# Spreading the background events (row maxima, transposed maxima, value and query/key pieces) over the units of each head group by estimated work

A Trainium2 kernel in raw Bass, reviewed for correctness before it was run.

## The reference

~~~python
import numpy as np
import jax
import jax.numpy as jnp
def _softmax(x, axis=-1):
    return jax.nn.softmax(x, axis=axis)
def _gelu(x):
    return jax.nn.gelu(x, approximate=True)
def _silu(x):
    return jax.nn.silu(x)
def _sigmoid(x):
    return jax.nn.sigmoid(x)
def _layernorm(x, axis=-1, eps=1e-05):
    m = jnp.mean(x, axis=axis, keepdims=True)
    v = jnp.var(x, axis=axis, keepdims=True)
    return (x - m) / jnp.sqrt(v + eps)
def _scatter_add(tgt, idx, src, axis=0):
    return tgt.at[idx].add(src)
def _segment_sum(src, seg, n):
    return jax.ops.segment_sum(src, seg, n)
kernel_name = 'mk_sandwich_d1_jaxref_r4_fad10a'
def setup_inputs(seed: int=0):
    np.random.seed(seed)
    _w = jnp.asarray
    def _L0_attn_setup():
        import jax, jax.numpy as jnp
        import numpy as np
        N_EMBD = 256
        N_HEAD = 16
        HEAD_DIM = N_EMBD // N_HEAD
        LATENT_DIM = N_EMBD // 2
        B, T = (4, 512)
        key = jax.random.key(seed)
        ks = jax.random.split(key, 5)
        def init(k, fan_in, fan_out):
            bound = 1.0 / np.sqrt(fan_in)
            return jax.random.uniform(k, (fan_in, fan_out), jnp.float32, -bound, bound)
        return {'x': jax.random.normal(ks[0], (B, T, N_EMBD), jnp.float32), 'Wc_down': init(ks[1], N_EMBD, LATENT_DIM), 'Wq_up': init(ks[2], LATENT_DIM, N_EMBD), 'Wkv_up': init(ks[3], LATENT_DIM, 2 * HEAD_DIM), 'Wc_proj': init(ks[4], N_EMBD, N_EMBD)}
    _L0_attn_in = _L0_attn_setup()
    def _L0_ffn_setup():
        import jax, jax.numpy as jnp
        import numpy as np
        E = 8
        D = 256
        F = 1024
        S, B = (512, 2)
        LN_EPS = 1e-05
        def _moe_forward(input_features, centroids, ln_g, ln_b, W1, b1, W2, b2):
            s, b, d = input_features.shape
            x = jnp.swapaxes(input_features, 0, 1).reshape(-1, d)
            logits = x.astype(jnp.float32) @ centroids.astype(jnp.float32).T
            assign = jnp.argmax(logits, axis=-1)
            onehot = jax.nn.one_hot(assign, E, dtype=x.dtype)
            disp = jnp.einsum('te,td->etd', onehot, x)
            mu = disp.mean(-1, keepdims=True)
            var = disp.var(-1, keepdims=True)
            xn = (disp - mu) * jax.lax.rsqrt(var + LN_EPS)
            xn = xn * ln_g[:, None, :] + ln_b[:, None, :]
            h = jax.nn.relu(jnp.einsum('etd,edf->etf', xn, W1) + b1[:, None, :])
            y = jnp.einsum('etf,efd->etd', h, W2) + b2[:, None, :]
            y = disp + y
            out = jnp.einsum('te,etd->td', onehot, y)
            return jnp.swapaxes(out.reshape(b, s, d), 0, 1)
        key = jax.random.key(seed)
        ks = jax.random.split(key, 8)
        scale_in = 1.0 / np.sqrt(D)
        scale_ff = 1.0 / np.sqrt(F)
        return {'input_features': jax.random.normal(ks[0], (S, B, D), dtype=jnp.float32), 'centroids': jax.random.normal(ks[1], (E, D), dtype=jnp.float32) * scale_in, 'ln_g': jnp.ones((E, D), dtype=jnp.float32), 'ln_b': jnp.zeros((E, D), dtype=jnp.float32), 'W1': jax.random.normal(ks[2], (E, D, F), dtype=jnp.float32) * scale_in, 'b1': jax.random.normal(ks[3], (E, F), dtype=jnp.float32) * 0.01, 'W2': jax.random.normal(ks[4], (E, F, D), dtype=jnp.float32) * scale_ff, 'b2': jax.random.normal(ks[5], (E, D), dtype=jnp.float32) * 0.01}
    _L0_ffn_in = _L0_ffn_setup()
    _d = {'L0_attn_x': _L0_attn_in['x'], 'L0_attn_Wc_down': _L0_attn_in['Wc_down'], 'L0_attn_Wq_up': _L0_attn_in['Wq_up'], 'L0_attn_Wkv_up': _L0_attn_in['Wkv_up'], 'L0_attn_Wc_proj': _L0_attn_in['Wc_proj'], 'L0_ffn_centroids': _L0_ffn_in['centroids'], 'L0_ffn_ln_g': _L0_ffn_in['ln_g'], 'L0_ffn_ln_b': _L0_ffn_in['ln_b'], 'L0_ffn_W1': _L0_ffn_in['W1'], 'L0_ffn_b1': _L0_ffn_in['b1'], 'L0_ffn_W2': _L0_ffn_in['W2'], 'L0_ffn_b2': _L0_ffn_in['b2']}
    _x0 = _d['L0_attn_x']
    _d['L0_attn_x'] = jax.random.normal(jax.random.fold_in(jax.random.key(seed), 1), (4, 1024, 256), dtype=_x0.dtype)
    del _x0
    return _d
def reference(L0_attn_x, L0_attn_Wc_down, L0_attn_Wq_up, L0_attn_Wkv_up, L0_attn_Wc_proj, L0_ffn_centroids, L0_ffn_ln_g, L0_ffn_ln_b, L0_ffn_W1, L0_ffn_b1, L0_ffn_W2, L0_ffn_b2):
    def _L0_attn_ref(x, Wc_down, Wq_up, Wkv_up, Wc_proj):
        import jax, jax.numpy as jnp
        import numpy as np
        N_EMBD = 256
        N_HEAD = 16
        HEAD_DIM = N_EMBD // N_HEAD
        LATENT_DIM = N_EMBD // 2
        B, T = (4, 512)
        Bsz, Tlen, C = x.shape
        latent = x @ Wc_down
        q = (latent @ Wq_up).reshape(Bsz, Tlen, N_HEAD, HEAD_DIM)
        kv = latent @ Wkv_up
        k, v = (kv[..., :HEAD_DIM], kv[..., HEAD_DIM:])
        scale = 1.0 / np.sqrt(HEAD_DIM)
        att = jnp.einsum('bthd,bsd->bhts', q, k) * scale
        causal = jnp.tril(jnp.ones((Tlen, Tlen), dtype=bool))
        att = jnp.where(causal[None, None], att, -jnp.inf)
        att = jax.nn.softmax(att, axis=-1)
        y = jnp.einsum('bhts,bsd->bthd', att, v).reshape(Bsz, Tlen, C)
        return y @ Wc_proj
    def _L0_ffn_ref(input_features, centroids, ln_g, ln_b, W1, b1, W2, b2):
        import jax, jax.numpy as jnp
        import numpy as np
        E = 8
        D = 256
        F = 1024
        S, B = (512, 2)
        LN_EPS = 1e-05
        def _moe_forward(input_features, centroids, ln_g, ln_b, W1, b1, W2, b2):
            s, b, d = input_features.shape
            x = jnp.swapaxes(input_features, 0, 1).reshape(-1, d)
            logits = x.astype(jnp.float32) @ centroids.astype(jnp.float32).T
            assign = jnp.argmax(logits, axis=-1)
            onehot = jax.nn.one_hot(assign, E, dtype=x.dtype)
            disp = jnp.einsum('te,td->etd', onehot, x)
            mu = disp.mean(-1, keepdims=True)
            var = disp.var(-1, keepdims=True)
            xn = (disp - mu) * jax.lax.rsqrt(var + LN_EPS)
            xn = xn * ln_g[:, None, :] + ln_b[:, None, :]
            h = jax.nn.relu(jnp.einsum('etd,edf->etf', xn, W1) + b1[:, None, :])
            y = jnp.einsum('etf,efd->etd', h, W2) + b2[:, None, :]
            y = disp + y
            out = jnp.einsum('te,etd->td', onehot, y)
            return jnp.swapaxes(out.reshape(b, s, d), 0, 1)
        return _moe_forward(input_features, centroids, ln_g, ln_b, W1, b1, W2, b2)
    x = L0_attn_x
    x = x + _layernorm(_L0_attn_ref(_layernorm(x, axis=-1), L0_attn_Wc_down, L0_attn_Wq_up, L0_attn_Wkv_up, L0_attn_Wc_proj), axis=-1)
    x = x + _layernorm(_L0_ffn_ref(_layernorm(x, axis=-1), L0_ffn_centroids, L0_ffn_ln_g, L0_ffn_ln_b, L0_ffn_W1, L0_ffn_b1, L0_ffn_W2, L0_ffn_b2), axis=-1)
    return x
_drawn_inputs = setup_inputs
def setup_inputs(seed=0):
    import zlib
    import numpy as np
    out = dict(_drawn_inputs(seed))
    spreads = {'L0_ffn_ln_g': (1.0, 0.2), 'L0_ffn_ln_b': (0.0, 0.311)}
    factors = {'L0_ffn_b1': 22.597, 'L0_ffn_b2': 8.0}
    for name, (base, spread) in spreads.items():
        noise = np.random.default_rng([zlib.crc32(name.encode()), seed]).standard_normal(out[name].shape)
        drawn = base * np.exp(spread * noise) if base else spread * noise
        out[name] = jnp.asarray(drawn.astype(out[name].dtype))
    for name, factor in factors.items():
        out[name] = (out[name] * factor).astype(out[name].dtype)
    return out
~~~

## The kernel before

This version passed the check below.

Parts that the change does not touch are left out, as marked.

~~~python
from contextlib import ExitStack
import concourse.bass as bass
import concourse.mybir as mybir
F32 = mybir.dt.float32
BF16 = mybir.dt.bfloat16
I32 = mybir.dt.int32
U32 = mybir.dt.uint32
ALU = mybir.AluOpType
ACT = mybir.ActivationFunctionType
AX = mybir.AxisListType.X
ds = bass.ds
P = 128
B, T, D = 4, 1024, 256
NTOK = B * T
NT = NTOK // P
TB = T // P
NH, HD = 16, 16
LAT = D // 2
GH = 4
NG = NH // GH
NQ = 512
QC = T // NQ
DC = D // P
EPS = 1e-5
SCALE = 1.0 / HD ** 0.5
LOWEST = -3.0e38
E, F = 8, 1024
FC = F // P
NPAR = 2 * DC + FC
NS = NT + E - 1
QPART = (0, 0, 0, 1, 1, 2)
KPART = (0, 1, 2, 0, 1, 0)
NR = len(QPART) * HD
KR = NR + 3
NB = B * NG
LATE = E - 2
QT = 4
RX = 4
OBT = 8
STEPS = [(c, j, max(0, j - c * (NQ // P)) * P) for c in range(QC) for j in range((c + 1) * (NQ // P))]
DIAG = [s for s, (c, j, off) in enumerate(STEPS) if j >= c * (NQ // P)]
LAST = len(STEPS) - 1
C0 = NQ // P - 1
PER = [max(1, NQ // (NQ - off) // 2 * 2) if NQ - off <= NQ // 2 else 1 for _, _, off in STEPS]
UNITS = [[tuple(range(h, h + per)) for h in range(0, GH, per)] for per in PER]
UNIT_AT = [sum(len(u) for u in UNITS[:s]) for s in range(len(STEPS) + 1)]
NU = UNIT_AT[-1]
RB = 4
RING = 4
STB = 3
SUMS = {0: (10,), 1: (11,), 3: (0,), 4: (1, 2), 5: (3,), 7: (4,), 8: (5,), 9: (6,), 10: (7,), 11: (8, 9)}
def unit_of(bank, s):
    w = NQ - STEPS[s][2]
    return bank[:, 0:PER[s] * w].rearrange("p (h q) -> p h q", h=PER[s])
BW = NQ // P
MS = GH * BW
def max_units(c):
    rows = [(h, i) for h in range(GH) for i in range(c * BW, (c + 1) * BW)]
    whole = [(h, i, k, NQ, (k + 1) * BW == i + 1) for h, i in rows for k in range((i + 1) // BW)]
    rests = [(h, i, (i + 1) // BW, (i + 1) % BW * P, True) for h, i in rows if (i + 1) % BW]
    pairs = []
    while rests:
        one = rests.pop(0)
        mate = next(k for k, two in enumerate(rests) if two[3] == NQ - one[3])
        pairs.append([one, rests.pop(mate)])
    return [[m] for m in whole] + pairs
SETS = [max_units(c) for c in range(QC)]
MAXES = SETS[0] + SETS[1]
NM = len(MAXES)
SET_FIRST = [0, len(SETS[0])]
SET_LAST = [len(SETS[0]) - 1, NM - 1]
M_STEPS = 4
FIRST = ("q00", "k", "q01", "q10", "q11")
FIRST_AT = {2: ("q00",), 3: ("k", "q01"), 4: ("q10", "q11")}
PIECES = {"q00": (0, 2), "q01": (0, 6), "k": (1, 3), "q10": (2, 2), "q11": (2, 6)}
ORDER = list(PIECES)
VALUES_AT = (1, 8)
KEYS_AT = (1, 9)
def piece_no(b, name):
    return (b - 1) * len(ORDER) + ORDER.index(name)
def rows_of(name):
    return 2 * QC * HD if name == "k" else P
LEAD = 38
EARLY = 22
MLAT = 5
def schedule():
    cols = [0.0]
    for n in range(NB):
        for s, (_, _, off) in enumerate(STEPS):
            for heads in UNITS[s]:
                cols.append(cols[-1] + len(heads) * (NQ - off) / NQ)
    c0 = cols[UNIT_AT[C0 + 1]]
    def reached(x):
        return EARLY + x * (c0 + LEAD - EARLY) / c0 if x < c0 else x + LEAD
    marks = []
    for r in range(NB):
        for n in range(NM):
            marks.append((NM * r + n, ("max", r, n)))
        for c in range(QC):
            marks.append((NM * r + SET_LAST[c] + MLAT + 0.5, ("m", r, c)))
    marks.append((SET_LAST[0] + 0.3, ("values", 0, None)))
    for b in range(1, B):
        for name, (g, s) in PIECES.items():
            marks.append((reached(cols[NU * (NG * (b - 1) + g) + UNIT_AT[s]]) + 0.2, ("piece", b, name)))
        g, s = VALUES_AT
        marks.append((reached(cols[NU * (NG * (b - 1) + g) + UNIT_AT[s]]) + 0.2, ("values", b, None)))
    marks.sort(key=lambda m: m[0])
    events = [e for _, e in marks]
    at = [sum(v < reached(x) for v, _ in marks) for x in cols]
    return events, at
EVENTS, EVENT_AT = schedule()
FOLD_AT = 6
DONE = []
for event in range(len(EVENTS)):
    if EVENTS[event][0] != "piece":
        DONE.append(event)
    if event and EVENTS[event - 1][0] == "piece":
        DONE.append(event - 1)
DONE_AT = [DONE.index(event) + 1 for event in range(len(EVENTS))]
def beyond(t, start):
    return not isinstance(t, int) or t > start
def inside(t, end):
    return not isinstance(t, int) or t < end
def past(eng, sem, n):
    if beyond(n, 0):
        eng.wait_ge(sem, n)
def alone(eng, spare):
    eng.sem_inc(spare, 1)
def build(nc, x, Wc_down, Wq_up, Wkv_up, Wc_proj, centroids, ln_g, ln_b, W1, b1, W2, b2, out):
    nc.disable_value_cache = True
    with ExitStack() as ctx:
        sb = lambda name, shape, dt=F32: ctx.enter_context(nc.sbuf_tensor(name, shape, dt))
        sem = lambda name: ctx.enter_context(nc.semaphore(name))
        x1_rows = nc.dram_tensor("x1_rows", (NTOK, D), F32, kind="Internal").ap()
        W1s = sb("W1s", [P, DC, E * F])
        ident = sb("ident", [P, P])
        identb = sb("identb", [P, P], BF16)
        eps = sb("eps", [P, 1])
        IDX = sb("IDX", [P, NS], I32)
        EX = sb("EX", [P, NS], I32)
        spare = sem("spare")
        w1_in = sem("w1_in")
        w2_in = sem("w2_in")
        w1_v = W1.rearrange("e (c p) f -> e p c f", p=P)
        w2_v = W2.rearrange("e (c p) d -> e p c d", p=P)
        Y = sb("Y", [P, NT * D])
        LT = sb("LT", [P, NTOK])
        LX = sb("LX", [P, NT, E])
        Wpx = sb("Wpx", [P, DC, D + E])
        xr_in = [sem(f"xr_in{k}") for k in range(RX)]
        xv = x.rearrange("b (i p) d -> p (b i) d", p=P)
        W2s = sb("W2s", [P, E, FC * D])
        PT = sb("PT", [P, NPAR, E])
        causal = sb("causal", [P, NQ])
        thirds = sb("thirds", [P, (2 * T + 3 * NQ) // 2])
        lg = causal[:, 0:NT * E].rearrange("p (t e) -> p t e", e=E)
        G = thirds[0:E, 0:NPAR * P]
        below = sb("below", [P, P], BF16)
        ones = sb("ones", [P, P], BF16)
        ints = sb("ints", [P, P], I32)
        intp = sb("intp", [P, 1], I32)
        eps2 = sb("eps2", [P, 1])
        first_x = [sem(f"first_x{t}") for t in range(8)]
        idx_ready = sem("idx_ready")
        attention(nc, eps, eps2, spare, xv, Wc_down, Wq_up, Wkv_up, Wc_proj, centroids, ident, identb, Y, W1s, w1_v, w1_in,
                  W2s, w2_v, w2_in, LT, LX, Wpx, xr_in, x1_rows, causal, thirds, lg, G, (ln_g, ln_b, b1),
                  (below, ones, ints, intp), IDX, EX, PT, first_x, idx_ready)
        experts(nc, spare, b2, ident, eps, eps2, Y, W1s, w1_in, W2s, w2_in, x1_rows, LT, IDX, EX, PT, first_x, out)
def load_w2(sp, W2s, w2_v, w2_in, e):
    sp.dma_start(W2s[:, e, :].rearrange("p (c d) -> p c d", c=FC), w2_v[e]).then_inc(w2_in, 16)
def gather_first(pool, Y, x1_rows, IDX, first_x, t):
    pool.indirect_dma_start(out=Y[:, t * D:(t + 1) * D], out_offset=None, in_=x1_rows[:, :],
                            in_offset=bass.IndirectOffsetOnAxis(ap=IDX[:, t:t + 1], axis=0),
                            bounds_check=NTOK - 1, oob_is_err=False).then_inc(first_x[t], 16)
def rows_in(LT, k):
    return LT[:, k * QT * D:(k + 1) * QT * D].rearrange("p (i d) -> p i d", d=D)
def attention(nc, eps, eps2, spare, xv, Wc_down, Wq_up, Wkv_up, Wc_proj, centroids, ident, identb, Y, W1s, w1_v, w1_in,
              W2s, w2_v, w2_in, LT, LX, Wpx, xr_in, x1_rows, causal, thirds, lg, G, params, masks, IDX, EX, PT, first_x,
              idx_ready):
    below, ones, ints, intp = masks
    with ExitStack() as ctx:
        sb = lambda name, shape, dt=F32: ctx.enter_context(nc.sbuf_tensor(name, shape, dt))
        sem = lambda name: ctx.enter_context(nc.semaphore(name))
        psum = lambda name, shape, dt=F32: ctx.enter_context(nc.psum_tensor(name, shape, dt))
        Wq = sb("Wq", [P, D])
        WqT = sb("WqT", [P, NG, HD, GH])
        Wkv = sb("Wkv", [P, 2 * HD])
        Q = W2s[:, 0:4, :].rearrange("p e f -> p (e f)").bitcast(BF16)\
            .rearrange("p (g c h q) -> p g c h q", g=NG, c=QC, h=GH)
        room_kv = sb("room_kv", [P, 4 * NQ])
        K = [room_kv[:, k * T // 2:(k + 1) * T // 2].bitcast(BF16) for k in range(2)]
        V = [room_kv[:, T + k * 2 * TB * HD:T + (k + 1) * 2 * TB * HD].rearrange("p (j d u) -> p j d u", j=TB, u=2)
             for k in range(2)]
        T3 = thirds[:, 0:T].bitcast(BF16).rearrange("p (n t) -> p n t", n=2)
        T1, T2 = (W2s[:, E - 1, k * T:(k + 1) * T].bitcast(BF16).rearrange("p (n t) -> p n t", n=2) for k in range(2))
        K1, K2, K3 = (thirds[0:2 * QC * HD, T + k * NQ // 2:T + (k + 1) * NQ // 2].bitcast(BF16) for k in range(3))
        R1 = sb("R1", [P, NQ])
        MP = [sb(f"MP{k}", [P, QC + 1, MS]) for k in range(2)]
        mx = sb("mx", [P, MS])
        mr = sb("mr", [P, 2, MS])
        NMX = [sb(f"NMX{c}", [P, 3, MS], BF16) for c in range(QC)]
        MT = [sb(f"MT{c}", [3 * MS, P], BF16) for c in range(QC)]
        junk = room_kv[:, 3 * NQ:4 * NQ].bitcast(BF16).rearrange("p (k q) -> p k q", k=2)
        masks_made = sem("masks_made")
        w_in = sem("w_in")
        wq_turned = sem("wq_turned")
        ones_set = sem("ones_set")
        eps_set = sem("eps_set")
        k_in = sem("k_in")
        q_in = [sem(f"q_in{g}") for g in range(NG)]
        def parts(name):
            if name == "k":
                return [t[:, :] for t in (K1, K2, K3)]
            c = int(name[-1])
            return [t[:, int(name[1]), c * NQ:(c + 1) * NQ] for t in (T1, T2, T3)]
        def weights(name):
            half = 2 * int(name[1])
            return WqT[:, half:half + 2, :, :].rearrange("p g d h -> p (g d h)")
        def piece(pe, b, name, bank):
            if name == "k":
                for c in range(QC):
                    last = pe.matmul(bank[2 * c * HD:2 * (c + 1) * HD, :], Wkv[:, :],
                                     LT[:, b * T + c * NQ:b * T + (c + 1) * NQ], start=True, stop=True)
                return last
            c = int(name[-1])
            return pe.matmul(bank, weights(name), LT[:, b * T + c * NQ:b * T + (c + 1) * NQ], start=True, stop=True)
        def send_keys(sp, b, part):
            for r in range(len(KPART)):
                for c in range(QC):
                    if KPART[r] == part:
                        sp.dma_start(K[b % 2][r * HD:(r + 1) * HD, c * NQ:(c + 1) * NQ],
                                     (K1, K2, K3)[part][2 * c * HD:(2 * c + 1) * HD, :]).then_inc(k_in, 16)
        def send_queries(sp, g, part):
            half, quarter = divmod(g, 2)
            rows = slice(quarter * GH * HD, (quarter + 1) * GH * HD)
            for r in range(len(QPART)):
                for c in range(QC):
                    if QPART[r] == part:
                        sp.dma_start(Q[r * HD:(r + 1) * HD, g, c, :, :].rearrange("d h q -> d (h q)"),
                                     (T1, T2, T3)[part][rows, half, c * NQ:(c + 1) * NQ]).then_inc(q_in[g], 16)
        bank = psum("bank", [P, 8, NQ])
        W = QT * D
        X = Y
        XN = [W1s[:, 0, (2 + k) * F:(3 + k) * F].rearrange("p (i d) -> p i d", i=QT) for k in range(2)]
        XT = [W1s[:, c, e * F:(e + 1) * F].rearrange("p (c t) -> p c t", c=DC) for c, e in ((1, 2), (1, 3), (0, 5))]
        Wd = W1s[:, 0, 4 * F:4 * F + DC * LAT].rearrange("p (c n) -> p c n", c=DC)
        LC = W1s[:, 0, 4 * F + D:4 * F + D + NQ]
        Cn = W1s[0:E, 0, 4 * F + D + NQ:5 * F]
        SD = sb("SD", [P, NT])
        CT = sb("CT", [P, DC, 2 * HD])
        fold = sb("fold", [P, 2, E])
        cm = sb("cm", [P, 2 * DC])
        st = [sb(f"x_st{k}", [P, QT, 6]) for k in range(3)]
        mv = [sb(f"x_mv{k}", [P, QT, 2]) for k in range(3)]
        rs = [sb(f"x_rs{k}", [P, QT]) for k in range(3)]
        root_eps = sb("root_eps", [P, 1])
        left = [R1] + [W1s[:, 1, 4 * F + k * NQ:4 * F + (k + 1) * NQ] for k in range(len(FIRST) - 1)]
        xtp = [bank[:, DC * k:DC * (k + 1), :] for k in range(2)]
        ltp = bank[:, 4, :]
        lxp = [bank[:, 5, :]] * (B - 1) + [bank[:, 3, :]]
        room = [bank[:, 6 + k, :] for k in range(2)]
        N1 = NT // QT
        x_in = [sem(f"x_in{t}") for t in range(N1)]
        stats = sem("stats")
        aggr = sem("aggr")
        sd_ready = sem("sd_ready")
        rstd = sem("rstd")
        xn_dve = sem("xn_dve")
        xn_pool = sem("xn_pool")
        xt_ready = sem("xt_ready")
        xt_copied = sem("xt_copied")
        lt_ready = sem("lt_ready")
        c_in = sem("c_in")
        c_step = sem("c_step")
        c_turned = sem("c_turned")
        c_copied = sem("c_copied")
        folds = sem("folds")
        lx_ready = sem("lx_ready")
        lx_copied = sem("lx_copied")
        lx_folded = sem("lx_folded")
        lx_done = sem("lx_done")
        lt_copied = sem("lt_copied")
        first_ready = sem("first_ready")
        first1 = sem("first1")
        first_left = sem("first_left")
        first2 = sem("first2")
        first3 = sem("first3")
        HT = QT - 1
        def x_of(t, i):
            return X[:, t * W + i * D:t * W + (i + 1) * D]
        def normalise(eng, t, i):
            return eng.tensor_scalar(XN[t % 2][:, i, :], x_of(t, i), mv[t % 3][:, i, 0:1], rs[t % 3][:, i:i + 1],
                                     ALU.subtract, ALU.mult)
        def spot(name):
            i = FIRST.index(name)
            return i, room[i % 2][0:rows_of(name), :], left[i][0:rows_of(name), :]
        def norm_sync(sp):
            for t in range(N1):
                sp.dma_start(X[:, t * W:(t + 1) * W].rearrange("p (i d) -> p i d", d=D),
                             xv[:, t * QT:(t + 1) * QT, :]).then_inc(x_in[t], 16)
# ... lines 301 to 411 left out
        def x_parts(pe, b):
# ... lines 413 to 415 left out
            for h in range(2):
                for c in range(DC):
                    at = 32 * (2 * h + c)
                    mm = pe.matmul(lxp[b][at:at + 32, :], CT[:, c, :], XT[(2 * b + h) % 3][:, c, :], start=True, stop=True)
            mm.then_inc(lx_ready, 1)
        def x_fold(pe, b):
# ... lines 422 to 427 left out
        def norm_tensor(pe):
# ... lines 429 to 432 left out
            for t in range(N1):
# ... lines 434 to 453 left out
                for name in FIRST_AT.get(t, ()):
# ... lines 455 to 458 left out
                    past(pe, first_left, i - 1)
                    piece(pe, 0, name, bank).then_inc(first_ready, 1)
        def norm_scalar(act):
            act.wait_ge(eps_set, 1)
# ... lines 463 to 500 left out
        PR = [W2s[:, 4 + k, :].rearrange("p (h q) -> p h q", h=GH) for k in range(RB - 1)]
        late = [W1s[:, c, LATE * F:E * F].rearrange("p (h q) -> p h q", h=GH) for c in range(DC)]
        PR.append(late[0])
        OS, DEN = [late[1][:, c, :] for c in range(QC)], [late[1][:, QC + c, :] for c in range(QC)]
        RC = [sb(f"RC{c}", [P, 2 * GH * NQ // P]) for c in range(QC)]
        den_rows = nc.dram_tensor("den_rows", (QC, 2 * GH, NQ), F32, kind="Internal").ap()
        YT = Y[:, :].rearrange("p (c t) -> p c t", c=DC)
        ST = [bank[:, k, :] for k in range(STB)]
        OB = bank[:, STB, :]
# ... lines 510 to 532 left out
        NQD = NT // QT
        rows = [rows_in(LT, k) for k in range(RX)]
        YC = Y[:, :].rearrange("p (c t) -> p c t", c=DC)
# ... lines 536 to 548 left out
        ROOT = 5
        SOON = 4
# ... lines 551 to 553 left out
        TE = NT + 1
        used = [0]
        def carve(*shape):
            size = 1
            for k in shape:
                size *= k
            at = used[0]
            used[0] += size
            assert used[0] <= 4 * NQ
            flat = room_kv[:, at:at + size]
            if len(shape) == 2:
                return flat.rearrange("p (a b) -> p a b", a=shape[0])
# ... lines 566 to 572 left out
        OH = carve(E * TE // 2).bitcast(BF16).rearrange("p (e t) -> p e t", e=E)
# ... lines 574 to 589 left out
        NQT = NT // OBT
        counts_q = Y[:, 0:OBT * P // 2].bitcast(BF16).rearrange("p (q t) -> p q t", t=OBT)
        counts_a = Y[:, NQ:NQ + OBT * NS // 2].bitcast(BF16).rearrange("p (a t) -> p a t", t=OBT)
        TQ = Y[:, 2 * NQ:2 * NQ + NT * P // 2].bitcast(BF16).rearrange("p (q t) -> p q t", t=NT)
        TA = Y[:, 6 * NQ:6 * NQ + NT * 3 * NS // 2].bitcast(BF16).rearrange("p (k a t) -> p k a t", k=3, t=NT)
# ... lines 595 to 607 left out
        def half_of(t):
            first = QT if t % 2 == 0 else 0
            return bank[:, first:first + QT, :]
        def pj(n):
            return half_of(n // QT)[:, n % QT, :]
# ... lines 613 to 630 left out
        MADE = 15
# ... lines 632 to 651 left out
        def route_tensor(pe):
            pe.wait_ge(wp_step, 6)
            for n in range(NT):
                if n == 0:
                    pe.wait_ge(normed, QC * NG * (B - 1) // 2)
                if n == QT:
                    pe.wait_ge(exp_done, NU * NB)
                if n == QT + 3:
                    pe.wait_ge(o_copied, QC * NB)
# ... lines 661 to 669 left out
        def route_scalar(act):
            for t in range(NQD):
# ... lines 672 to 677 left out
                act.activation(sd2[:, t * QT:(t + 1) * QT], ssq[:, t * QT:(t + 1) * QT], ACT.Sqrt, bias=eps[:, :],
                               scale=1.0 / D).then_inc(sd2_ready, 1)
        def route_vector(dve, begin, end):
            def logits(t):
                cols = slice(t * QT, (t + 1) * QT)
                dve.wait_ge(lg_step, 2 * t + 1)
                dve.tensor_tensor(lg[:, cols, :], tl[t % 2][:, :, :], LX[:, cols, :], ALU.add).then_inc(lg_step, 1)
            for t in range(begin, end):
                cols = slice(t * QT, (t + 1) * QT)
                n = ROOT * t
                dve.wait_ge(sd2_ready, t + 1)
                dve.reciprocal(rs2[:, cols], sd2[:, cols]).then_inc(root, 1)
                dve.wait_ge(root, n + 1)
                dve.scalar_tensor_tensor(out=nt[0][:, cols], in0=ssq[:, cols], scalar=EPS * D, in1=rs2[:, cols],
                                         op0=ALU.add, op1=ALU.mult).then_inc(root, 1)
                dve.wait_ge(root, n + 2)
                dve.tensor_tensor(nt[1][:, cols], nt[0][:, cols], rs2[:, cols], ALU.mult).then_inc(root, 1)
                dve.wait_ge(root, n + 3)
                dve.tensor_scalar(nt[2][:, cols], nt[1][:, cols], -0.5 / D, 1.5, ALU.mult, ALU.add).then_inc(root, 1)
                dve.wait_ge(root, n + 4)
                dve.tensor_tensor(nt[0][:, cols], nt[2][:, cols], rs2[:, cols], ALU.mult).then_inc(root, 1)
                dve.wait_ge(root, n + 5)
                past(dve, lg_step, 2 * (t - 1))
                dve.tensor_tensor(tl[t % 2][:, :, :], half_of(t)[:, :, D:D + E],
                                  nt[0][:, cols].unsqueeze(2).broadcast_to([P, QT, E]), ALU.mult).then_inc(lg_step, 1)
                if t == NQD - 1:
                    logits(t)
# ... lines 705 to 732 left out
        def choose(dve):
            dve.wait_ge(made, MADE)
            dve.wait_ge(lg_step, 2 * NQD)
            dve.tensor_reduce(best, lg, AX, ALU.max).then_inc(rt, 1)
            dve.wait_ge(rt, 1)
            dve.tensor_tensor(tie, lg, over(best, [P, NT, E], 2), ALU.is_equal).then_inc(rt, 1)
            dve.wait_ge(rt, 2)
            dve.tensor_tensor(tie, tie, over(prio, [P, NT, E], 1), ALU.mult).then_inc(rt, 1)
            dve.wait_ge(rt, 3)
            dve.tensor_reduce(best, tie, AX, ALU.max).then_inc(rt, 1)
            dve.wait_ge(rt, 4)
            dve.tensor_tensor(OH[:, :, 1:TE], tie.rearrange("p t e -> p e t"), over(best, [P, E, NT], 1),
# ... lines 745 to 796 left out
        def _(pe):
            def values(b, bank):
                for j in range(TB):
                    last = pe.matmul(bank[:, j * HD:(j + 1) * HD], LT[:, b * T + j * P:b * T + (j + 1) * P],
# ... lines 801 to 805 left out
            def maxes(r, n, bank):
                b, g = divmod(r, NG)
                if n == 0:
                    pe.wait_ge(k_in, 16 * QC * len(QPART) * (b + 1))
                    pe.wait_ge(q_in[g], 16 * QC * len(QPART) * (b + 1))
                at = 0
                for h, i, k, w, _ in MAXES[n]:
                    last = pe.matmul(bank[:, at:at + w], Q[0:NR, g, i // BW, h, i % BW * P:(i % BW + 1) * P],
                                     K[b % 2][0:NR, k * NQ:k * NQ + w], start=True, stop=True)
                    at += w
                return last
            def event(k):
                kind, a, b = EVENTS[k]
                if k >= RING:
                    pe.wait_ge(ring_done, DONE_AT[k - RING])
                bank = ring[k % RING]
                if kind == "max":
                    last = maxes(a, b, bank)
                elif kind == "m":
                    last = neg_max(a, b, bank)
                elif kind == "values":
                    last = values(a, bank)
                else:
                    last = piece(pe, a, b, bank[0:rows_of(b), :])
                last.then_inc(ring_ready, 1)
            def scores(n, s, u):
                c, j, off = STEPS[s]
                b, g = divmod(n, NG)
                if u == UNIT_AT[s] and j == 0:
                    pe.wait_ge(m_in[g][c], 16 * (b + 1))
                t = NU * n + u
                if t >= STB:
                    pe.wait_ge(exp_done, t - STB + 1)
# ... lines 839 to 843 left out
            def pv(n, s):
                c, j, off = STEPS[s]
                pe.wait_ge(exp_done, NU * n + UNIT_AT[s + 1])
                if s in DIAG:
                    pe.wait_ge(masked, len(DIAG) * n + DIAG.index(s) + 1)
# ... lines 849 to 852 left out
                if s == 0 and n % NG == 0:
                    pe.wait_ge(ring_done, DONE_AT[EVENTS.index(("values", n // NG, None))])
                for h in range(GH):
                    last = pe.matmul(OB[32 * h:32 * h + 32, off:NQ],
# ... lines 857 to 870 left out
            for n in range(NB):
                for s in range(len(STEPS)):
                    for u in range(UNIT_AT[s], UNIT_AT[s + 1]):
                        scores(n, s, u)
                        for k in range(EVENT_AT[NU * n + u], EVENT_AT[NU * n + u + 1]):
                            event(k)
                    for t in SUMS.get(s, ()):
# ... lines 878 to 901 left out
        def _(act):
            def second(b, name):
                act.wait_ge(ring_done, DONE_AT[EVENTS.index(("piece", b, name))])
                parts_sent(act, b, name)
                act.activation(parts(name)[1], R1[0:rows_of(name), :], ACT.Copy).then_inc(part2, 1)
# ... lines 907 to 911 left out
            for n in range(NB):
                b, g = divmod(n, NG)
                for s, (c, j, off) in enumerate(STEPS):
# ... lines 915 to 917 left out
                    for u in range(UNIT_AT[s], UNIT_AT[s + 1]):
                        heads = UNITS[s][u - UNIT_AT[s]]
                        act.wait_ge(st_ready, NU * n + u + 1)
                        if u == UNIT_AT[s] and t >= RB:
                            act.wait_ge(pv_done, t - RB + 1)
                        act.activation(PR[t % RB][:, heads[0]:heads[-1] + 1, off:NQ], unit_of(ST[(NU * n + u) % STB], s),
                                       ACT.Exp, scale=SCALE).then_inc(exp_done, 1)
                    if s == C0 + 3:
# ... lines 926 to 933 left out
        def _(dve):
# ... lines 935 to 937 left out
            def residual(k):
# ... lines 939 to 942 left out
                dve.tensor_tensor(R1[0:rows, :], ring[k % RING][0:rows, :], parts(name)[0], ALU.subtract)\
                   .then_inc(ring_done, 1)
            def values(k, b):
                v = ring[k % RING][:, 0:TB * HD].rearrange("p (j d) -> p j d", j=TB)
                past(dve, pv_done, len(STEPS) * NG * (b - 1))
# ... lines 948 to 953 left out
            def take_max(k, r, n):
# ... lines 955 to 958 left out
                if any(chunk[-1] for chunk in chunks):
                    past(dve, ring_done, done - 2)
                at = 0
                for h, i, key, w, diag in chunks:
                    c = i // BW
                    dst = MP[r % 2][:, c + key, h * BW + i % BW:h * BW + i % BW + 1]
                    src = ring[k % RING][:, at:at + w]
                    if diag:
                        op = dve.tensor_tensor_reduce(junk[:, done % 2, at:at + w], src, causal[:, NQ - w:NQ], 1.0, LOWEST,
                                                      ALU.add, ALU.max, dst)
                    else:
                        op = dve.tensor_reduce(dst, src, AX, ALU.max)
                    at += w
                op.then_inc(ring_done, 1)
            def merge(k, r):
                dve.wait_ge(ring_done, DONE_AT[k])
                past(dve, nmx_ready, QC * r)
                dve.tensor_tensor(mx[:, :], MP[r % 2][:, 1, :], MP[r % 2][:, 2, :], ALU.max).then_inc(merged, 1)
            def inverse(n, c):
                dve.wait_ge(o_out[c], 32 * (n + 1))
                dve.reciprocal(RC[c][:, :], RC[c][:, :]).then_inc(inverted, 1)
            def centre_rows():
# ... lines 981 to 985 left out
                for c in range(DC):
                    dve.tensor_scalar(Wpx[:, c, 0:D], Wpx[:, c, 0:D], cm[:, DC + c:DC + c + 1], None, ALU.add)\
                       .then_inc(wp_step, 1)
            def events(lo, hi):
                for k in range(lo, hi):
                    kind, a, b = EVENTS[k]
                    dve.wait_ge(ring_ready, k + 1)
                    if kind == "max":
                        take_max(k, a, b)
                    elif kind == "m":
                        max_rows(k, a, b)
                    elif kind == "values":
                        values(k, a)
                    else:
                        first_part(k, a, b)
                    if k and EVENTS[k - 1][0] == "piece":
                        residual(k - 1)
                    if EVENTS[k][0::2] == ("max", SET_LAST[1]) and a == NB - 1:
                        merge(k, a)
                    if k and EVENTS[k - 1][0::2] == ("max", SET_LAST[1]) and EVENTS[k - 1][1] < NB - 1:
                        merge(k - 1, EVENTS[k - 1][1])
            norm_vector(dve)
            dve.wait_ge(masks_made, 6)
            dve.wait_ge(ones_set, 6)
            events(0, FOLD_AT + 2)
            x_logits(dve, B - 1)
            events(FOLD_AT + 2, EVENT_AT[0])
            for n in range(NB):
                for s in range(len(STEPS)):
                    events(EVENT_AT[NU * n + UNIT_AT[s]], EVENT_AT[NU * n + UNIT_AT[s + 1]])
                    if n == NB - 1 and s == 4:
                        centre_rows()
# ... lines 1018 to 1033 left out
        def _(pool):
# ... lines 1035 to 1039 left out
            def split_max(r, c):
                k = EVENTS.index(("max", r, SET_LAST[c]))
                pool.wait_ge(ring_done, DONE_AT[k])
                if r:
# ... lines 1044 to 1065 left out
            def splits(lo, hi):
                for k in range(lo, hi):
                    kind, r, n = EVENTS[k]
                    if kind == "max" and n in SET_LAST:
                        split_max(r, SET_LAST.index(n))
            norm_gpsimd(pool)
            splits(0, EVENT_AT[0])
            for n in range(NB):
                b, g = divmod(n, NG)
                for s in range(len(STEPS)):
                    t = len(STEPS) * n + s
                    if s in DIAG:
                        off = STEPS[s][2]
                        pool.wait_ge(exp_done, NU * n + UNIT_AT[s + 1])
                        alone(pool, spare)
                        p = PR[t % RB][:, :, off:off + P]
                        pool.affine_select(out=p, in_=p, compare_op=ALU.is_ge, fill=0.0, base=0,
                                           pattern=[[0, GH], [1, P]], channel_multiplier=-1).then_inc(masked, 1)
                    splits(EVENT_AT[NU * n + UNIT_AT[s]], EVENT_AT[NU * n + UNIT_AT[s + 1]])
                    for name in PIECES:
                        if (g, s - 2) == PIECES[name] and b < B - 1:
# ... lines 1087 to 1099 left out
        def _(sp):
# ... lines 1101 to 1129 left out
            def sends(lo, hi):
                for k in range(lo, hi):
                    kind, r, c = EVENTS[k]
                    if kind == "m":
                        send_max(r, c)
            norm_sync(sp)
            queries(0, 1)
            sends(0, EVENT_AT[0])
            for n in range(NB):
                b, g = divmod(n, NG)
                for s in range(len(STEPS)):
# ... lines 1141 to 1146 left out
                    if s == 4 and n == NB - 3:
                        sp.dma_start(Wpx[:, :, 0:D], Wc_proj.rearrange("(c p) n -> p c n", p=P)).then_inc(wp_in, 16)
                        for last in (("piece", B - 1, "q11"), ("values", B - 1, None)):
                            sp.wait_ge(ring_ready, EVENTS.index(last) + 1)
                        for g in range(NG):
# ... lines 1152 to 1155 left out
                    if s == 4 and n >= NB - 2:
                        sp.wait_ge(exp_done, NU * n)
                        for e in ((0, 1), (2,))[n - NB + 2]:
                            load_w2(sp, W2s, w2_v, w2_in, e)
                    if s == 4 and n < LATE:
                        sp.dma_start(W1s[:, :, n * F:(n + 1) * F], w1_v[n]).then_inc(w1_in, 16)
                    if b < B - 1:
                        if s == 1 and g:
                            sp.wait_ge(exp_done, NU * n)
                            queries(b + 1, g - 1)
                        if (g, s) == KEYS_AT:
                            keys(b + 1)
                    if s == 1 and g == 0 and b:
                        sp.wait_ge(exp_done, NU * n)
                        queries(b, NG - 1)
                    sends(EVENT_AT[NU * n + UNIT_AT[s]], EVENT_AT[NU * n + UNIT_AT[s + 1]])
                    if s == 3 and n:
                        send_out(n - 1, 1)
# ... lines 1174 to 1183 left out
            send_out(NB - 1, 1)
            sp.wait_ge(st_ready, NU * NB)
            load_w2(sp, W2s, w2_v, w2_in, NG - 1)
            at = 0
            for part in params:
                sp.dma_start(G[:, at:at + part.shape[1]], part[:, :]).then_inc(par_in, 16)
                at += part.shape[1]
            route_sync(sp, store_den, spread_den)
def experts(nc, spare, b2, ident, eps, eps2, Y, W1s, w1_in, W2s, w2_in, x1_rows, LT, IDX, EX, PT, first_x, out):
    with ExitStack() as ctx:
        sb = lambda name, shape, dt=F32: ctx.enter_context(nc.sbuf_tensor(name, shape, dt))
        sem = lambda name: ctx.enter_context(nc.semaphore(name))
        psum = lambda name, shape, dt=F32: ctx.enter_context(nc.psum_tensor(name, shape, dt))
        RING = 8
        FH = F // NQ
        b2s = sb("b2s", [P, E * D])
        XG = sb("XG", [P, D])
        X1, XF = Y[:, 0:RING * D], Y[:, RING * D:2 * RING * D]
        XN = sb("XNf", [P, D])
        XNT = sb("XNT", [P, DC, P])
        WS = LT[:, 0:DC * F].rearrange("p (c f) -> p c f", c=DC)
        HT = [LT[:, DC * F + k * F:DC * F + (k + 1) * F].rearrange("p (f t) -> p f t", f=FC) for k in range(2)]
# ... lines 1206 to 1208 left out
        O = sb("O", [P, D])
# ... lines 1210 to 1241 left out
        AHEAD = 3
# ... lines 1243 to 1245 left out
        def norms_of(t):
            have = [k for k, u in enumerate((t - 1, t + AHEAD)) if 0 <= u < NS]
            return have[0], have[-1] + 1
        def steps(eng, step, first, end):
            for t in range(first):
                step(t, t % 2)
            with eng.Fori(0, (end - first) // 2) as t2:
                for i in range(first, first + 2):
                    step(2 * t2 + i, i % 2)
            for t in range(first + (end - first) // 2 * 2, NS):
                step(t, t % 2)
        def ring(buf, t):
# ... lines 1258 to 1306 left out
        def _(pe):
# ... lines 1308 to 1313 left out
            def up(t, k):
                pe.wait_ge(xnt_ready, DC * (t + 1))
                for i in range(FH):
                    pe.wait_ge(ws_ready, FH * t + i + 1)
                    for f in range(FC // FH):
                        at = (i * (FC // FH) + f) * P
                        for c in range(DC):
                            mm = pe.matmul(hp[k][i][:, f, :], WS[:, c, at:at + P], XNT[:, c, :],
                                           start=c == 0, stop=c == DC - 1)
                    mm.then_inc(h_ready, 1)
# ... lines 1324 to 1445 left out
_INS = ['L0_attn_x', 'L0_attn_Wc_down', 'L0_attn_Wq_up', 'L0_attn_Wkv_up', 'L0_attn_Wc_proj', 'L0_ffn_centroids',
        'L0_ffn_ln_g', 'L0_ffn_ln_b', 'L0_ffn_W1', 'L0_ffn_b1', 'L0_ffn_W2', 'L0_ffn_b2']
_OUTS = [((4, 1024, 256), 'float32')]
def kernel(**inputs):
# ... lines 1450 to 1455 left out
    for name in _INS:
        a = _np.ascontiguousarray(inputs[name])
        arrays[f"in_{name}_dram"] = a
        args.append(nc.dram_tensor(f"in_{name}_dram", a.shape, _mybir.dt.from_np(a.dtype), kind="ExternalInput").ap())
    for i, (shape, dtype) in enumerate(_OUTS):
        dt = _mybir.dt.from_np(_np.dtype(dtype))
        args.append(nc.dram_tensor(f"out_{i}_dram", shape, dt, kind="ExternalOutput").ap())
# ... lines 1463 to 1467 left out
~~~

## The change

The attention loop interleaves score units with background events that prepare later head groups, and `EVENT_AT` says after which unit each event is issued. The change keeps the event order and the number of events due at each group boundary. Inside every group from the second on, it places events in proportion to the score columns done, using a `WORK` weight per event kind. A heavy piece of 2.2 then takes the room of about two maxima, so the engines see an even load instead of bursts.

~~~diff
--- before.py
+++ after.py
@@ -82,8 +82,9 @@
     return 2 * QC * HD if name == "k" else P
 LEAD = 38
 EARLY = 22
 MLAT = 5
+WORK = {"max": 1.0, "m": 0.3, "values": 0.5, "piece": 2.2}
 def schedule():
     cols = [0.0]
     for n in range(NB):
         for s, (_, _, off) in enumerate(STEPS):
@@ -106,8 +107,16 @@
         marks.append((reached(cols[NU * (NG * (b - 1) + g) + UNIT_AT[s]]) + 0.2, ("values", b, None)))
     marks.sort(key=lambda m: m[0])
     events = [e for _, e in marks]
     at = [sum(v < reached(x) for v, _ in marks) for x in cols]
+    for n in range(1, NB):
+        first, end = at[NU * n], at[NU * (n + 1)]
+        load = [0.0]
+        for kind, _, _ in events[first:end]:
+            load.append(load[-1] + WORK[kind])
+        for u in range(NU):
+            share = (cols[NU * n + u] - cols[NU * n]) / (cols[NU * (n + 1)] - cols[NU * n]) * load[-1]
+            at[NU * n + u] = first + sum(k <= share for k in load[1:])
     return events, at
 EVENTS, EVENT_AT = schedule()
 FOLD_AT = 6
 DONE = []
~~~

## The check

The check is the build for the chip, then a run in the instruction-level simulator with its race detector on. The run must end, and the outputs must be finite and agree with the reference within bounds. The ways it can end:

A. it passes
B. a data race: two accesses to the same memory (SBUF, PSUM or DRAM) that nothing orders, a PSUM bank conflict among them
C. a semaphore race: a wait that different increments can meet, or an increment or clear that is not ordered with a wait and can change what the wait sees
D. deadlock or hang: instructions wait on each other for ever, whether the build finds the cycle, the simulator stops, or the run times out
E. NaN or inf turns up in an output or on the way
F. wrong values: finite, but they differ from the reference by more than the check allows
G. a read of memory that was never written or still holds another tile's data, or an access out of bounds
H. the build refuses the kernel: no space, an operand or instruction that the hardware rules do not allow, or a check of the builder such as low-precision accumulation
I. the chip stops the program with an error

## The review, before the run

The change touches only `at`, hence `EVENT_AT`. `EVENTS`, `DONE` and `DONE_AT` are unchanged, so every semaphore total is unchanged. What can break is position: an event may move past a wait on the same engine that needs its result.

**Geometry.** There are 12 steps and `UNIT_AT` = 0,4,8,10,11,15,19,23,27,31,35,37,38, so `NU` = 38. The columns per group are 10 for c=0 and 26 for c=1, 36 in all. `NM` = 36, `SET_LAST` = [9, 35], and `reached(x) = x + 38` from x = 10 on.

**Shape of the table.** It stays monotone. At u=0 the share is 0 and gives `first`; no entry exceeds `end`, and `at[NU * (n + 1)]` is read before group n+1 rewrites its own entries. No event is lost or doubled. PE, DVE, Pool and SP all take their ranges from the same table. Safe.

**Ring slots.** `pe.wait_ge(ring_done, DONE_AT[k - RING])` and `dve.wait_ge(ring_ready, k + 1)` go by event index, not by position. Safe.

**K, Q, V reuse.** `k_in`, `q_in`, `exp_done`, `pv_done` and `ring_done` guard these buffers independently of the table. No new unordered access is visible.

**Pieces.** They slip later. In group 4, q00 ends at load 8.3 + 2.2 = 10.5 of 41, so it needs column 9.2 and is issued after unit 10 instead of unit 8. In group 5, "k" goes from unit 10 to unit 12, with its residual behind the next event at unit 13. ACT's `second` waits for that residual. `scores` runs only `STB` = 3 units ahead of the exps, so the slack is small. ACT's exact call site is not shown, so this cannot be fully closed.

**The "m" events.** `scores` holds PE at each chunk's first unit: `if u == UNIT_AT[s] and j == 0: pe.wait_ge(m_in[g][c], 16 * (b + 1))`. For c=1 that is step 4, unit 11. The data comes from event ("m", n, 1), marked at 36n + 40.5. The events of group n start at 36n + 38, so this one belongs to group n itself and must be issued before unit 11 of the same group.

- Groups 1 to 14: three maxima precede it, so its cumulative load is 3.3. Group 14 is the tightest of these with total load 34 + 0.6 = 34.6. The share at unit 4 is 4/36 · 34.6 = 3.84, which is at least 3.3. The event is issued in step 0. Safe.
- Group 15: `first` counts marks below 540 + 38 = 578, which includes the last max at 575. The only remaining mark is ("m", 15, 1) at 580.5; pieces and values ended in earlier groups. So `load` = [0, 0.3]. The test `k <= share` needs share ≥ 0.3, which means all 36 columns. At u=37 the share is 35/36 · 0.3 = 0.292. Every entry for u = 0..37 equals `first`, and only `at[NU * NB]` includes the event.

PE therefore issues ("m", 15, 1) after `scores(15, 11, 37)`. At unit 11 it first waits for `m_in[3][1] >= 64`. The sends for r = 3, 7, 11 give 48; the fourth is `send_max(15, 1)`. SP reaches that at step 11 through `sends(...)`, and it depends on the ring event PE has not issued.

PE is stuck. ACT then waits on `st_ready` for unit 11 of group 15, and DVE, Pool and SP wait behind them. Engines meet only through semaphores (the Trainium skill, "Trainium Architecture — The Big Picture"), so nothing else can release PE.

Under the old rule `reached` passed 580.5 at column 3, so the event was issued after unit 2, well ahead of unit 11.

**Numerics, shapes, space.** No operand, dtype or allocation changes, so nothing here adds a NaN, a bound or a build refusal.

The place deserving least trust is the `share` rule in the last group, where one light event is the whole load and is deferred to the group's end.

Chances: A 2%, B 1%, C 1%, D 94%, E 0.5%, F 0.5%, G 0.5%, H 0.3%, I 0.2%.

Forecast: D

## The result

The version deadlocked.

~~~text
DeadlockException: Deadlock detected!
simulate(): machine quiescent with 8 timeline(s) still parked — deadlock:
  core 0 I-10176: parked on SemWait { wait: SyncWait { sync_type: semaphore, id: 178, ant_name: Some("o_copied"), wait_mode: sem_ge_imm, wait_value: Some(31), wait_reg: None }, receive_overhead_ns: 0 }
  core 0 I-4192: parked on SemWait { wait: SyncWait { sync_type: semaphore, id: 170, ant_name: Some("m_in3_1"), wait_mode: sem_ge_imm, wait_value: Some(64), wait_reg: None }, receive_overhead_ns: 12 }
  core 0 I-6047: parked on SemWait { wait: SyncWait { sync_type: semaphore, id: 174, ant_name: Some("st_ready"), wait_mode: sem_ge_imm, wait_value: Some(582), wait_reg: None }, receive_overhead_ns: 4 }
  core 0 I-8381: parked on SemWait { wait: SyncWait { sync_type: semaphore, id: 189, ant_name: Some("wp_turned"), wait_mode: sem_ge_imm, wait_value: Some(1), wait_reg: None }, receive_overhead_ns: 7 }
  core 0 I-8383: parked on DeviceAcquire { device: Engine { engine: DVE, component: WAIT_STAGE }, role: OTHER, parts: DeviceParts { mask: 65535, mode: 0 } }
  core 0 I-8385: parked on DeviceAcquire { device: Engine { engine: DVE, component: WAIT_STAGE }, role: OTHER, parts: DeviceParts { mask: 65535, mode: 0 } }
  core 0 I-8387: parked on DeviceAcquire { device: Engine { engine: DVE, component: WAIT_STAGE }, role: OTHER, parts: DeviceParts { mask: 65535, mode: 0 } }
  core 0 I-9532: parked on SemWait { wait: SyncWait { sync_type: semaphore, id: 175, ant_name: Some("exp_done"), wait_mode: sem_ge_imm, wait_value: Some(601), wait_reg: None }, receive_overhead_ns: 8 }
  Core 0: PE waits for SP, SP waits for ACT, ACT waits for PE.
  The program has branches, so an instruction said to be still to come may never run.
  Core 0: PE is stuck at I-4192 (EventSemaphore, just before kernel.py:850): m_in3_1 (Sem170) is 48 and must be >= 64. SP I-10183 (DMACopy, kernel.py:1122) would add 16, but comes 4 instructions after I-10176, where SP is stuck.
  Core 0: SP is stuck at I-10176 (DMACopy, kernel.py:1128): o_copied (Sem178) is 30 and must be >= 31. ACT I-6075 (Activation, kernel.py:919) would add 1, but comes 16 instructions after I-6047, where ACT is stuck; 1 more instruction would add to it.
  Core 0: ACT is stuck at I-6047 (EventSemaphore, just before kernel.py:932): st_ready (Sem174) is 581 and must be >= 582. PE I-4193 (Matmult, kernel.py:850) would add 1, but comes 1 instruction after I-4192, where PE is stuck; 26 more instructions would add to it.
[cut]
~~~

## The repair

A later version passed the same check. Against the failing version:

~~~diff
--- before.py
+++ after.py
@@ -102,19 +102,19 @@
     marks.append((SET_LAST[0] + 0.3, ("values", 0, None)))
     for b in range(1, B):
         for name, (g, s) in PIECES.items():
             marks.append((reached(cols[NU * (NG * (b - 1) + g) + UNIT_AT[s]]) + 0.2, ("piece", b, name)))
         g, s = VALUES_AT
         marks.append((reached(cols[NU * (NG * (b - 1) + g) + UNIT_AT[s]]) + 0.2, ("values", b, None)))
     marks.sort(key=lambda m: m[0])
     events = [e for _, e in marks]
     at = [sum(v < reached(x) for v, _ in marks) for x in cols]
-    for n in range(1, NB):
+    for n in range(1, NB - 2):
         first, end = at[NU * n], at[NU * (n + 1)]
         load = [0.0]
         for kind, _, _ in events[first:end]:
             load.append(load[-1] + WORK[kind])
         for u in range(NU):
             share = (cols[NU * n + u] - cols[NU * n]) / (cols[NU * (n + 1)] - cols[NU * n]) * load[-1]
             at[NU * n + u] = first + sum(k <= share for k in load[1:])
     return events, at
 EVENTS, EVENT_AT = schedule()
~~~

## Why

The fault is in two lines of the new loop in `schedule()`: `share = (cols[NU * n + u] - cols[NU * n]) / (cols[NU * (n + 1)] - cols[NU * n]) * load[-1]` and `at[NU * n + u] = first + sum(k <= share for k in load[1:])`. They place an event only by its part of its own group's load. They ignore when that event's result is needed.

**The deadline.** `scores` holds PE at the first unit of each chunk with `pe.wait_ge(m_in[g][c], 16 * (b + 1))`. For group 15 (b = 3, g = 3), chunk 1 begins at step 4, unit 11, and the wait asks for 64. Groups 3, 7 and 11 have given 48, so the last 16 must come from event ("m", 15, 1).

**The placement.** That event is marked at 36·15 + 35 + 5.5 = 580.5. Group 15 starts at 540 + 38 = 578. All maxima lie at 575 or earlier, and every other event is earlier still. So the event is the only one in the group, and `load` is [0, 0.3].

The last unit of the group is one column wide, so at u = 37 the share is 35/36 · 0.3 = 0.292, below 0.3. Every entry for u = 0 to 37 therefore equals `first`. Only the untouched end entry includes the event, so PE issues it after unit 37.

**Who waits for whom.**
- PE reaches the wait of unit 11 first and the event after unit 37 later. I-4192 waits with `m_in3_1` at 48, needing 64.
- ACT has the exps of group 15 in unit order. 582 = 38·15 + 11 + 1, so I-6047 waits for unit 11, which PE has not issued.
- SP would issue the missing send in its step 11 range, since its `sends` ranges come from the same table as PE's events. Its `o_copied` wait for 31 comes earlier in its stream: the tool puts I-10183 four instructions after I-10176. The increment it needs is ACT's I-6075, after I-6047.

This closes the printed cycle: PE waits for SP, SP waits for ACT, ACT waits for PE. Freeing SP alone would not help, because the ring event behind the send stands later in PE's own stream. The `exp_done` wait for 601 = 570 + 31 fits Pool at step 8. DVE's wait on `wp_turned` fits step 7, ahead of the step 11 range in which DVE would take the event.

**The repair.** The single changed line, `for n in range(1, NB - 2):`, leaves groups 14 and 15 on the old rule. Under that rule 580.5 is passed at column 3, so the event follows unit 2. SP then sends it in step 0, ahead of the waits that now block. This removes the cycle itself; the check is not merely silenced.

The share rule is unchanged for groups 1 to 13. It still contains no deadline; it works there because a dense load puts the "m" event early.

Leaving out group 14 does not look necessary. Its load is 34.6, the "m" event sits at cumulative load 3.3, and the share at unit 4 is 3.84, so it would be issued after unit 3. By this count `range(1, NB - 1)` would also end the deadlock (not run). The evidence does not settle whether group 14 was left out for another reason.

## On a chip

Yes, it would hang on a chip too: PE waits on a semaphore whose last increment depends on an instruction later in its own stream. This rests on the code and on the Trainium skill's "Debugging Trainium Hangs", which lists unsatisfiable semaphore waits as a cause of kernel hangs; no chip run is shown.

## The review in hindsight

The review was right in cause and letter. The deciding step was computing the table for group 15 separately: "`load` = [0, 0.3]. The test `k <= share` needs share ≥ 0.3, which means all 36 columns." Setting that beside the `m_in` wait at unit 11 gave the 48 against 64 that the tool printed, and the ACT wait at unit 11.

One detail was left general. The review names the send's dependence on "the ring event PE has not issued" and says only that SP waits behind PE and ACT. In the run SP stops earlier in its stream than that send, at `o_copied` 31, so the printed cycle goes through ACT. The dependence named in the review also closes a loop, so the forecast does not suffer.

The doubt left open about later pieces and ACT's `second` did not show as a hang: the run passed the groups that hold the pieces and stopped only in group 15.

## What to carry to other kernels

When a change moves work between slots of a static schedule shared by several engines, write down for each event the first wait that needs its result, and check the new slot against it in every group. Check the first and last groups separately: a rule that issues an event once the share done covers the event's whole load, as here, pushes a lone event to the end of its group, however light it is. Unchanged semaphore totals do not rule out deadlock, because an increment may now stand behind its own waiter in one engine's stream.
